# A change to a kernel

A Trainium2 kernel in Tile for eight cores. Each change is traced through the code before it is run; then its result is given, and at the end why.

## The inputs

From the reference program:

~~~python
kernel_name = 'mk_macaron_d1_jaxref_r8_ecfd3b'
~~~

The reference program's inputs, by name, type and shape, before any split over the cores:

~~~text
L0_attn_x: bfloat16 [8, 256, 128]
L0_attn_Wq: bfloat16 [512, 128]
L0_attn_Wk: bfloat16 [512, 128]
L0_attn_Wv: bfloat16 [1024, 128]
L0_attn_Wg: bfloat16 [1024, 128]
L0_attn_Wo: bfloat16 [128, 1024]
L0_attn_gn_weight: bfloat16 [1024]
L0_attn_gn_bias: bfloat16 [1024]
L0_ffn_ln1_g: bfloat16 [128]
L0_ffn_ln1_b: bfloat16 [128]
L0_ffn_w_qkv: bfloat16 [128, 384]
L0_ffn_b_qkv: bfloat16 [384]
L0_ffn_w_o: bfloat16 [128, 128]
L0_ffn_b_o: bfloat16 [128]
L0_ffn_ln2_g: bfloat16 [128]
L0_ffn_ln2_b: bfloat16 [128]
L0_ffn_gate_w: bfloat16 [128, 8]
L0_ffn_gate_b: bfloat16 [8]
L0_ffn_W1: bfloat16 [8, 128, 512]
L0_ffn_b1: bfloat16 [8, 512]
L0_ffn_W2: bfloat16 [8, 512, 128]
L0_ffn_b2: bfloat16 [8, 128]
~~~

## The kernel

This version passes the check below.

~~~python
from types import SimpleNamespace
import numpy as np
import ml_dtypes
import concourse.bass as bass
import concourse.tile as tile
from concourse import mybir
F32 = mybir.dt.float32
BF = mybir.dt.bfloat16
I32 = mybir.dt.int32
AF = mybir.ActivationFunctionType
ALU = mybir.AluOpType
AX = mybir.AxisListType
EPS = 1e-5
LIMIT = 60.0
SC = 8.0 ** -0.5
CF = 0.25
KB = 1.0 / (128.0 * CF)
MESH = ("core_a", "core_b", "hbm")
def input_shard_spec():
    return {"L0_attn_x": (MESH, None, None)}
def _tables():
    p = np.arange(128)
    t = np.arange(256, dtype=np.float64)
    inv = 1.0 / 10000.0 ** ((p % 32) * 2 / 64.0)
    ang = t[None, :] * inv[:, None]
    sgn = np.where(p % 64 < 32, -1.0, 1.0)[:, None]
    tab = np.zeros((128, 4, 2, 2, 256))
    for ot in range(4):
        h = ot * 2 + p // 64
        s = np.log2(1.0 - 2.0 ** (-5.0 - h))
        gq = 2.0 ** (t[None, :] * s[:, None]) / 8.0
        gk = 2.0 ** (-t[None, :] * s[:, None])
        tab[:, ot, 0, 0] = np.cos(ang) * gq
        tab[:, ot, 0, 1] = np.sin(ang) * gq * sgn
        tab[:, ot, 1, 0] = np.cos(ang) * gk
        tab[:, ot, 1, 1] = np.sin(ang) * gk * sgn
    return tab.reshape(128, -1).astype(np.float32).astype(ml_dtypes.bfloat16)
def kernel(tc, ins, outs):
    nc = tc.nc
    out = outs[0]
    I = {k.replace("L0_", ""): v for k, v in ins.items()}
    with tc.sbuf_pool(name="w", bufs=1) as W, tc.sbuf_pool(name="act", bufs=1) as P, \
            tc.sbuf_pool(name="rot", bufs=3) as R2, tc.sbuf_pool(name="hid", bufs=5) as RH, \
            tc.psum_pool(name="pa", bufs=2) as PA, tc.psum_pool(name="pb", bufs=4) as PB:
        cnt = [0]
        def pa(dt=F32):
            cnt[0] += 1
            return PA.tile([128, 1024], dt, tag="A", name=f"pa{cnt[0]}")
        def pb(dt=F32, n=512):
            cnt[0] += 1
            return PB.tile([128, n], dt, tag="B", name=f"pb{cnt[0]}")
        def sb(shape, dt, name):
            cnt[0] += 1
            return P.tile(shape, dt, name=f"{name}_{cnt[0]}")
        def wt(shape, dt, name):
            return W.tile(shape, dt, name=name)
        with tc.manual_schedule():
            body(nc, tc, I, W, R2, RH, pa, pb, sb, wt)
            x3 = body.x3
            every = W.tile([128, 8, 2, 128], BF, name="every")
            with tc.collective(replica_groups=[list(range(8))], shared_outs=[every[:]], sems=2) as cc:
                for a in range(2):
                    cc.remote_dma_broadcast_einops(every[:, :, a, :], x3[:, 128 * a:128 * a + 128],
                                                   remote_sem=cc.sems[a], repeat="R p f -> S p R f")
                for a in range(2):
                    cc.wait_inc(cc.sems[a], 16, acquire=[every[:, :, a, :]])
        nc.sync.dma_start(out=out[:, :, :].rearrange("r (p a) d -> p r a d", a=2), in_=every[:])
def body(nc, tc, I, W, R2, RH, pa, pb, sb, wt):
    V, S, G, T = nc.vector, nc.scalar, nc.gpsimd, nc.tensor
    with tc.manual_schedule():
        S.preload_act_table_set("natural_log_exp_and_others")
        tab_d = nc.inline_tensor(_tables(), name="tab_d")
        x0 = wt([128, 2, 128], BF, "x0")
        vb = wt([128, 8], BF, "vb")
        vg = wt([8, 2, 128], BF, "vg")
        wqkv = wt([128, 384], BF, "wqkv")
        w1 = wt([128, 8, 512], BF, "w1")
        w2 = wt([128, 8, 4, 128], BF, "w2")
        b1b = wt([128, 8, 512], BF, "b1b")
        woTf = wt([128, 128], BF, "woTf")
        wo_f = wt([128, 128], BF, "wo_f")
        gw_b = wt([128, 8], BF, "gw_b")
        gb_bc = wt([128, 8], BF, "gb_bc")
        b2r = wt([8, 128], BF, "b2r")
        nv = wt([128, 8, 128], BF, "nv")
        wqT = wt([128, 2, 2, 512], BF, "wqT")
        wgT = wt([128, 1024], BF, "wgT")
        tab = wt([128, 4, 2, 2, 256], BF, "tab")
        woT = wt([128, 8, 128], BF, "woT")
        def ld(dst, src):
            nc.sync.dma_start(out=dst, in_=src)
        def ldv(c0, name, n=1):
            nc.sync.dma_start(out=vb[:, c0:c0 + n], in_=I[name].rearrange("(c p) -> p c", p=128),
                              allow_slow_non_contiguous=True)
        def ldt(dst, name):
            nc.sync.dma_start_transpose(out=dst, in_=I[name][:, :])
        def ldw1(e, n):
            e = slice(e, e + n)
            nc.sync.dma_start(out=w1[:, e], in_=I["ffn_W1"][e].rearrange("e d f -> d e f"))
        def ldw2(e, n):
            e = slice(e, e + n)
            nc.sync.dma_start(out=w2[:, e], in_=I["ffn_W2"][e].rearrange("e (p j) d -> p e j d", j=4))
        def ldb1(e, n):
            nc.sync.dma_start(out=b1b[:, e:e + n, :].rearrange("p e f -> p (e f)"),
                              in_=I["ffn_b1"][e:e + n].rearrange("e f -> (e f)").rearrange("(o n) -> o n", o=1)
                              .to_broadcast([128, 512 * n]))
        def ldgb():
            nc.sync.dma_start(out=gb_bc[:],
                              in_=I["ffn_gate_b"].rearrange("(o d) -> o d", o=1).to_broadcast([128, 8]))
        def ldtab(ot):
            nc.sync.dma_start(out=tab[:, ot].rearrange("p b c t -> p (b c t)"), in_=tab_d[:, 1024 * ot:1024 * ot + 1024])
        ones = wt([128, 128], BF, "ones")
        m16 = wt([128, 16], BF, "m16")
        ident = wt([128, 128], BF, "ident")
        epsc = wt([128, 2], F32, "epsc")
        warm = wt([128, 512], BF, "warm")
        M4 = wt([128, 4, 128], BF, "M4")
        m4 = wt([128, 4], BF, "m4")
        cen = wt([128, 128], BF, "cen")
        identf = wt([128, 128], F32, "identf")
        cmask = wt([128, 128], BF, "cmask")
        sel = wt([128, 8, 128], BF, "sel")
        ebig = wt([128, 8, 128], BF, "ebig")
        v9s = [wt([128, 2, 16, 9], BF, f"v9_{i}") for i in range(2)]
        safes = [wt([128, 2, 128], BF, f"safe{i}") for i in range(2)]
        V.memset(ones[:], 1.0)
        def c_m16():
            G.affine_select(out=m16[:], in_=ones[:, 0:16], pattern=[[-8, 16]], compare_op=ALU.is_ge, fill=0.0, base=0,
                            channel_multiplier=1)
            G.affine_select(out=m16[:], in_=m16[:], pattern=[[8, 16]], compare_op=ALU.is_ge, fill=0.0, base=7,
                            channel_multiplier=-1)
        def c_id():
            G.affine_select(out=ident[:], in_=ones[:], pattern=[[-1, 128]], compare_op=ALU.is_equal, fill=0.0, base=0,
                            channel_multiplier=1)
        def c_eps():
            V.memset(epsc[:, 0:1], EPS)
            V.memset(epsc[:, 1:2], EPS * EPS)
        def c_warm():
            V.memset(warm[:], 0.0)
        def c_M4():
            V.tensor_reduce(out=m4[:], in_=m16[:].rearrange("p (g j) -> p j g", j=4), axis=AX.X, op=ALU.max)
            V.tensor_copy(M4[:], m4[:].unsqueeze(2).to_broadcast([128, 4, 128]))
        def heat(n):
            if n:
                wp = pb()
                T.matmul(wp[:], lhsT=warm[:, 0:128], rhs=warm[:], start=True, stop=True)
        vc = wt([128, 7], F32, "vc")
        def col(i):
            return vc[:, i:i + 1]
        def c_vb():
            V.tensor_copy(vc[:, 0:5], vb[:, 0:5])
        def c_v9(n):
            G.memset(v9s[n][:], 1.0)
        def c_idf():
            G.tensor_copy(identf[:], ident[:])
        def c_cen():
            G.tensor_scalar_add(cen[:], ident[:], -1.0 / 128)
        def c_lc():
            G.tensor_copy(vc[:, 5:7], vb[:, 5:7])
            G.tensor_scalar_mul(bkb[:], vb[:, 6:7], KB)
            G.tensor_scalar(LC[:], cen[:], col(5), bkb[:], ALU.mult, ALU.add)
        def c_cb(i):
            c = (4, 6, 7)[i]
            G.tensor_copy(cb_[:, i, :], vb[:, c:c + 1].to_broadcast([128, 128]))
        def c_safe(n):
            G.memset(safes[n][:], 0.0)
        def c_gwg():
            G.tensor_scalar_mul(gwg[:], gw_b[:], col(5))
        def c_ebig():
            G.memset(ebig[:], 0.0)
            G.memset(ebig[:].rearrange("p h c -> p (h c)")[:, 0:1024:129], 1.0 / 128)
        def c_sel():
            G.affine_select(out=sel[:], in_=ones[:].unsqueeze(1).to_broadcast([128, 8, 128]),
                            pattern=[[-1, 8], [0, 128]], compare_op=ALU.is_equal, fill=0.0, base=0,
                            channel_multiplier=1)
        def c_cmask():
            G.affine_select(out=cmask[:], in_=ones[:], pattern=[[1, 128]], compare_op=ALU.is_ge, fill=0.0, base=0,
                            channel_multiplier=-1)
        def copy(eng, dst, src, bias=None):
            if eng is S:
                S.copy(dst, src) if bias is None else S.activation(dst, src, AF.Identity, bias=bias)
            else:
                eng.tensor_copy(dst, src) if bias is None else eng.tensor_scalar_add(dst, src, bias)
        w1a = wt([128, 8, 512], BF, "w1a")
        LC = wt([128, 128], BF, "LC")
        bkb = wt([128, 1], F32, "bkb")
        gwg = wt([128, 8], F32, "gwg")
        bobs = wt([128, 264], F32, "bobs")
        bobc, bob, gbb = bobs[:, 0:128], bobs[:, 128:256], bobs[:, 256:264]
        woc = wt([128, 128], BF, "woc")
        cb_ = wt([128, 3, 128], BF, "colb")
        pp = {}
        def w1m(e):
            pp["w1", e] = ps = pb()
            T.matmul(ps[:], lhsT=LC[:], rhs=w1[:, e, :], start=True, stop=True)
        def w1e(e):
            V.scalar_tensor_tensor(w1a[:, e, :], b1b[:, e, :], KB, pp["w1", e][:], ALU.mult, ALU.add)
        def wocm():
            pp["woc"] = ps = pb()
            T.matmul(ps[:, 0:128], lhsT=woTf[:], rhs=cen[:], start=True, stop=True)
        def woce(eng):
            copy(eng, woc[:], pp["woc"][:, 0:128])
        def smallm():
            pp["small"] = ps = pb()
            T.matmul(ps[:, 0:128], lhsT=cb_[:, 0, :], rhs=woc[:], start=True, stop=False)
            T.matmul(ps[:, 0:128], lhsT=cb_[:, 2, :], rhs=cen[:], start=False, stop=True)
            T.matmul(ps[:, 128:256], lhsT=cb_[:, 0, :], rhs=wo_f[:], start=True, stop=False)
            T.matmul(ps[:, 128:256], lhsT=cb_[:, 2, :], rhs=ident[:], start=False, stop=True)
            T.matmul(ps[:, 256:264], lhsT=cb_[:, 1, :], rhs=gw_b[:], start=True, stop=False)
            T.matmul(ps[:, 256:264], lhsT=ident[:], rhs=gb_bc[:], start=False, stop=True)
        def smalle(eng):
            copy(eng, bobs[:], pp["small"][:, 0:264])
        wvT = wt([128, 8, 128], BF, "wvT")
        wow = wt([128, 8, 128], BF, "wow")
        wob = wt([128, 8, 128], BF, "wob")
        gnc = wt([128, 2, 8], F32, "gnc")
        def rotw(w, s, eng):
            o = wqT[:, w, 0, :].rearrange("p (b s i) -> p b s i", s=2, i=32)
            r = wqT[:, w, 1, :].rearrange("p (b s i) -> p b s i", s=2, i=32)
            copy(eng, r[:, :, s, :], o[:, :, 1 - s, :])
        def wvm(half):
            pp["wv", half] = ps = pb()
            for h in range(4):
                T.matmul(ps[:, 128 * h:128 * h + 128], lhsT=nv[:, 4 * half + h, :], rhs=cen[:], start=True, stop=True)
        def wve(half, eng):
            copy(eng, wvT[:, 4 * half:4 * half + 4, :].rearrange("p a b -> p (a b)"), pp["wv", half][:])
        def gnm():
            pp["gn"] = ps = pb(BF, 1024)
            for i in range(2):
                T.transpose(ps[:, 8 * i:8 * i + 8], vg[:, i, :], ident[0:8, 0:8])
        def gne(eng):
            copy(eng, gnc[:].rearrange("p a b -> p (a b)"), pp["gn"][:, 0:16])
        def wosc(i, k, eng):
            hs = slice(4 * k, 4 * k + 4)
            dst = (wow, wob)[i]
            eng.tensor_tensor(out=dst[:, hs], in0=woT[:, hs],
                              in1=gnc[:, i, hs].unsqueeze(2).to_broadcast([128, 4, 128]), op=ALU.mult)
        def stats(xt, mv, a):
            st = sb([128, 6], F32, "st")
            V.bn_stats(out=st[:], in_=xt[:, a, :])
            V.bn_aggr(out=mv[:, a, :], in_=st[:])
        def rstd(dst, src, scale=1.0, bias=None):
            l = sb([128, src.shape[-1]], F32, "l")
            S.activation(l[:], src, AF.Ln, bias=epsc[:, 0:1] if bias is None else bias, scale=scale)
            S.activation(dst, l[:], AF.Exp, scale=-0.5)
        shared = {"PT": sb([128, 2, 2, 16, 128], BF, "PT"), "q4": sb([128, 2, 4, 128], BF, "q4")}
        def ffn(xin, n, last):
            q_ = lambda a: slice(128 * a, 128 * a + 128)
            mv = sb([128, 2, 2], F32, "mv")
            r2 = sb([128, 2], F32, "r2")
            r1 = sb([128, 2], F32, "r1")
            h = sb([128, 2, 128], BF, "h")
            hT = sb([128, 256], BF, "hT")
            hp, qp = {}, {}
            qs = sb([128, 256], BF, "qs")
            kT = sb([128, 256], BF, "kT")
            q4 = shared["q4"]
            xp = sb([128, 2, 128], F32, "xp")
            v9 = v9s[n]
            def st(a):
                stats(xin, mv, a)
            def rl2(a):
                rstd(r2[:, a:a + 1], mv[:, a, 1:2], 1.0 + EPS, epsc[:, 1:2])
            def rl1():
                rstd(r1[:], mv[:, :, 1])
            def hn(a):
                V.tensor_scalar(h[:, a, :], xin[:, a, :], mv[:, a, 0:1], r2[:, a:a + 1], ALU.subtract, ALU.mult)
            def ht(a):
                hp[a] = pb(BF, 1024)
                T.transpose(hp[a][:, 0:128], h[:, a, :], ident[:])
            def hte(a, eng):
                if eng is S:
                    S.activation(hT[:, q_(a)], hp[a][:, 0:128], AF.Identity, bias=col(1), scale=col(0))
                else:
                    V.tensor_scalar(hT[:, q_(a)], hp[a][:, 0:128], col(0), col(1), ALU.mult, ALU.add)
            def mask_q(a, eng):
                eng.tensor_tensor(out=q4[:, a], in0=M4[:], in1=qs[:, q_(a)].unsqueeze(1).to_broadcast([128, 4, 128]),
                                  op=ALU.mult)
            def qm(a):
                qp[a] = pb()
                T.matmul(qp[a][:, 0:128], lhsT=wqkv[:, 0:128], rhs=hT[:, q_(a)], start=True, stop=True)
            def km(a):
                if a == 0:
                    qp["k"] = pa()
                T.matmul(qp["k"][:, 512 * a:512 * a + 128], lhsT=wqkv[:, 128:256], rhs=hT[:, q_(a)], start=True,
                         stop=True)
            def vm(a):
                if a == 0:
                    qp["v"] = pa()
                T.matmul(qp["v"][:, 512 * a:512 * a + 128], lhsT=hT[:, q_(a)], rhs=wqkv[:, 256:384], start=True,
                         stop=True)
            def xpv(a, eng):
                eng.tensor_scalar(xp[:, a, :], xin[:, a, :], mv[:, a, 0:1], r1[:, a:a + 1], ALU.subtract, ALU.mult)
            def qe(a, eng):
                copy(eng, qs[:, q_(a)], qp[a][:, 0:128], col(2))
            def ke(a, eng):
                copy(eng, kT[:, q_(a)], qp["k"][:, 512 * a:512 * a + 128])
            def ve(a, eng):
                copy(eng, v9[:, a, :, 0:8], qp["v"][:, 512 * a:512 * a + 128].rearrange("p (h d) -> p h d", d=8))
            PT = shared["PT"]
            on = sb([128, 2, 128], BF, "on")
            safe = safes[n]
            fl = sb([128, 1], I32, "fl")
            xpc = sb([128, 2, 128], F32, "xpc")
            bx = sb([128, 2, 128], F32, "bx")
            sps = {}
            def sc(c):
                a, hg, kt = c // 4, (c // 2) % 2, c % 2
                sps[c] = sp = pa()
                for i in range(2):
                    g = 2 * hg + i
                    ps = slice(32 * g, 32 * g + 32)
                    T.matmul(sp[:, 512 * i:512 * i + 512], lhsT=kT[ps, q_(kt)],
                             rhs=q4[ps, a].rearrange("p h q -> p (h q)"), start=True, stop=True)
            def ex(c):
                a, hg, kt = c // 4, (c // 2) % 2, c % 2
                S.activation(PT[:, kt, a, 8 * hg:8 * hg + 8, :].rearrange("p h q -> p (h q)"), sps[c][:], AF.Exp,
                             scale=SC)
            avs = {}
            def av(a, hg):
                if hg == 0:
                    avs[a] = pb()
                v = avs[a][:, 0:144].rearrange("p (h c) -> p h c", c=9)
                for i in range(8 * hg, 8 * hg + 8):
                    for kt in range(2):
                        T.matmul(v[:, i, :], lhsT=PT[:, kt, a, i, :], rhs=v9[:, kt, i, :], start=(kt == 0),
                                 stop=(kt == 1))
            def avn(a, hg):
                v = avs[a][:, 0:144].rearrange("p (h c) -> p h c", c=9)
                hs = slice(8 * hg, 8 * hg + 8)
                rc = sb([128, 8], F32, "rcf")
                V.reciprocal(rc[:], v[:, hs, 8])
                V.tensor_tensor(out=on[:, a, 64 * hg:64 * hg + 64].rearrange("p (h c) -> p h c", c=8),
                                in0=v[:, hs, 0:8], in1=rc[:].unsqueeze(2).to_broadcast([128, 8, 8]), op=ALU.mult)
            def select(a, hs):
                V.copy_predicated(on[:, a, hs], fl[:, 0:1].to_broadcast([128, hs.stop - hs.start]), safe[:, a, hs])
            bd = {}
            def bound1():
                aq = sb([128, 2], F32, "aq")
                V.tensor_reduce(out=aq[:, 0:1], in_=qs[:], axis=AX.X, op=ALU.max, apply_absolute_value=True)
                V.tensor_reduce(out=aq[:, 1:2], in_=kT[:], axis=AX.X, op=ALU.max, apply_absolute_value=True)
                bd["pr"] = sb([128, 128], BF, "pr")
                V.tensor_scalar(bd["pr"][:], ones[:], aq[:, 0:1], aq[:, 1:2], ALU.mult, ALU.mult)
            def bound2m():
                bd["bp"] = bp = pb()
                T.matmul(bp[:, 0:16], lhsT=bd["pr"][:], rhs=m16[:], start=True, stop=True)
            def bound2e():
                bm = sb([128, 1], F32, "bm")
                V.tensor_reduce(out=bm[:], in_=bd["bp"][:, 0:16], axis=AX.X, op=ALU.max)
                V.tensor_scalar(fl[:], bm[:], LIMIT / SC, None, ALU.is_gt)
            def fallback():
                rv = nc.values_load(fl[0:1, 0:1], min_val=0, max_val=1)
                with tc.If(rv != 0):
                    with tc.For_i(0, 16) as hd:
                        sp = pb()
                        tp = pb(BF, 1024)
                        km = R2.tile([128, 256], BF, name="km")
                        V.tensor_tensor(out=km[:], in0=kT[:], in1=m16[:, bass.ds(hd, 1)].to_broadcast([128, 256]),
                                        op=ALU.mult)
                        for a in range(2):
                            T.matmul(sp[:, 0:256], lhsT=qs[:, q_(a)], rhs=km[:], start=True, stop=True)
                            nm = R2.tile([128, 1], F32, name="nm")
                            V.tensor_reduce(out=nm[:], in_=sp[:, 0:256], axis=AX.X, op=ALU.max, negate=True)
                            V.tensor_scalar_mul(nm[:], nm[:], SC)
                            pe = R2.tile([128, 256], BF, name="pe")
                            S.activation(pe[:], sp[:, 0:256], AF.Exp, bias=nm[:], scale=SC)
                            for kt in range(2):
                                T.transpose(tp[:, q_(kt)], pe[:, q_(kt)], ident[:])
                            pt = R2.tile([128, 256], BF, name="pts")
                            V.tensor_copy(pt[:], tp[:, 0:256])
                            avp = sp[:, 256:265]
                            for kt in range(2):
                                T.matmul(avp, lhsT=pt[:, q_(kt)],
                                         rhs=v9[:, kt, bass.ds(hd, 1), :].rearrange("p h c -> p (h c)"),
                                         start=(kt == 0), stop=(kt == 1))
                            rc = R2.tile([128, 1], F32, name="rc")
                            V.reciprocal(rc[:], sp[:, 264:265])
                            V.tensor_scalar_mul(safe[:, a, bass.ds(hd * 8, 8)], sp[:, 256:264], rc[:])
            oT = sb([128, 256], BF, "oT")
            yT, hf, hb = {}, {}, {}
            ops = {}
            def o_T(a):
                ops[a] = pb(BF, 1024)
                T.transpose(ops[a][:, 0:128], on[:, a, :], ident[:])
            def o_e(a, eng):
                copy(eng, oT[:, q_(a)], ops[a][:, 0:128])
            def xpc_(a, eng):
                eng.tensor_tensor(out=xpc[:, a, :], in0=xp[:, a, :], in1=bobc, op=ALU.add)
            def bx_(eng):
                eng.tensor_tensor(out=bx[:], in0=xp[:], in1=bob.unsqueeze(1).to_broadcast([128, 2, 128]), op=ALU.add)
                eng.tensor_scalar_mul(bx[:], bx[:], 0.5)
                eng.tensor_tensor(out=bx[:], in0=bx[:], in1=xin[:], op=ALU.add)
            def y_0(a):
                yT[a] = pb()
                T.matmul(yT[a][:, 0:128], lhsT=xpc[:, a, :], rhs=identf[:], start=True, stop=False)
            def y_T(a):
                T.matmul(yT[a][:, 0:128], lhsT=woc[:], rhs=oT[:, q_(a)], start=False, stop=True)
            sy, ys = {}, {}
            def sq(a, eng):
                sy[a] = sb([128, 128], BF, "sqy")
                if eng is S:
                    S.activation(sy[a][:], yT[a][:, 0:128], AF.Square)
                else:
                    ys[a] = sb([128, 128], F32, "ys")
                    V.tensor_copy(ys[a][:], yT[a][:, 0:128])
                    V.tensor_tensor(out=sy[a][:], in0=ys[a][:], in1=ys[a][:], op=ALU.mult)
            def sumsq(a):
                T.matmul(yT[a][:, 128:256], lhsT=ones[:], rhs=sy[a][:], start=True, stop=True)
            rb = {}
            def rs(a):
                rb[a] = sb([128, 128], F32, "rb")
                rstd(rb[a][:], yT[a][:, 128:256], 1.0 / 128)
            def hfe(a):
                hf[a] = sb([128, 128], F32, "hf")
                V.tensor_tensor(out=hf[a][:], in0=yT[a][:, 0:128], in1=rb[a][:], op=ALU.mult)
            def hbe(a, eng):
                hb[a] = sb([128, 128], BF, "hb")
                copy(eng, hb[a][:], hf[a][:], CF)
            lp, ew, acc = {}, {}, sb([128, 2, 128], F32, "acc")
            def gate_mm(a):
                lp[a] = pb()
                T.matmul(lp[a][:, 256:264], lhsT=hf[a][:], rhs=gwg[:], start=True, stop=True)
            gt, ge = {}, {}
            def gate1(a):
                gt[a] = sb([128, 16], F32, "lg")
                V.tensor_tensor(out=gt[a][:, 0:8], in0=lp[a][:, 256:264], in1=gbb, op=ALU.add)
                V.max(out=gt[a][:, 8:16], in_=gt[a][:, 0:8])
                ge[a] = sb([128, 10], F32, "eg")
                V.tensor_scalar(ge[a][:], gt[a][:, 0:10], gt[a][:, 8:9], None, ALU.subtract)
            def gexp(a):
                S.activation(ge[a][:], ge[a][:], AF.Exp)
            def gate2(a):
                em = sb([128, 8], F32, "em")
                V.scalar_tensor_tensor(em[:], gt[a][:, 0:8], gt[a][:, 9:10], ge[a][:, 0:8], ALU.is_ge, ALU.mult)
                den = sb([128, 1], F32, "den")
                V.tensor_scalar(den[:], ge[a][:, 9:10], 2.0, 2.0, ALU.mult, ALU.add)
                rd = sb([128, 1], F32, "rd")
                V.reciprocal(rd[:], den[:])
                ew[a] = sb([128, 8], F32, "ew")
                V.tensor_scalar_mul(ew[a][:], em[:], rd[:])
            ewT = {}
            def base1(a):
                T.transpose(lp[a][0:8, 128:256], ew[a][:], identf[:])
            def base1e(a, eng):
                ewT[a] = sb([8, 128], BF, "ewT")
                if eng is S:
                    S.mul(ewT[a][:], lp[a][0:8, 128:256], 2.0)
                else:
                    eng.tensor_scalar_mul(ewT[a][:], lp[a][0:8, 128:256], 2.0)
            def base2(a):
                T.matmul(lp[a][:, 0:128], lhsT=oT[:, q_(a)], rhs=wo_f[:], start=True, stop=False)
                T.matmul(lp[a][:, 0:128], lhsT=ewT[a][:], rhs=b2r[:], start=False, stop=True)
            def base2e(a):
                V.scalar_tensor_tensor(acc[:, a, :], lp[a][:, 0:128], 0.5, bx[:, a, :], ALU.mult, ALU.add)
            up, hid, dn = {}, {}, {}
            def up_(a, u):
                up[a, u] = p = pa()
                for i in range(2):
                    for j in range(4):
                        T.matmul(p[:, 512 * i + 128 * j:512 * i + 128 * j + 128],
                                 lhsT=w1a[:, 2 * u + i, :].rearrange("p (c j) -> p j c", j=4)[:, j, :], rhs=hb[a][:],
                                 start=True, stop=True)
                hid[a, u] = RH.tile([128, 2, 512], BF, name="hid")
            def act(a, u, split):
                hflat = hid[a, u][:].rearrange("p e f -> p (e f)")
                if split:
                    S.activation(hid[a, u][:, 0, :], up[a, u][:, 0:512], AF.Relu)
                    V.tensor_scalar_max(hid[a, u][:, 1, :], up[a, u][:, 512:1024], 0.0)
                else:
                    S.activation(hflat, up[a, u][:], AF.Relu)
            def dn_(a, u):
                dn[a, u] = p = pb()
                for i in range(2):
                    for j in range(4):
                        T.matmul(p[:, q_(i)], lhsT=hid[a, u][:, i, 128 * j:128 * j + 128], rhs=w2[:, 2 * u + i, j, :],
                                 start=(j == 0), stop=(j == 3))
            res = acc if not last else wt([128, 256], BF, "mine")
            def comb(a, e):
                dst = acc[:, a, :]
                if last and e == 7:
                    dst = res[:, q_(a)]
                V.scalar_tensor_tensor(dst, dn[a, e // 2][:, q_(e % 2)], ew[a][:, e:e + 1], acc[:, a, :], ALU.mult,
                                       ALU.add)
            return SimpleNamespace(**locals())
        def retention(x1):
            h = sb([128, 2, 128], BF, "rh")
            hT = sb([128, 256], BF, "rhT")
            mv = sb([128, 2, 2], F32, "rmv")
            rr = sb([128, 2], F32, "rrr")
            qk = sb([128, 4, 2, 256], BF, "qk")
            vt = sb([128, 2, 8, 128], BF, "vt")
            sg = sb([128, 8, 256], BF, "sg")
            ST = sb([128, 8, 3, 128], BF, "ST")
            sqo = sb([128, 8, 256], BF, "sqo")
            og = sb([128, 8, 256], BF, "og")
            u = sb([128, 8, 256], BF, "u")
            x2 = sb([128, 2, 128], F32, "x2")
            hp = {}
            def st(a):
                stats(x1, mv, a)
            def ln(a):
                rstd(rr[:, a:a + 1], mv[:, a, 1:2])
            def hn(a):
                V.tensor_scalar(h[:, a, :], x1[:, a, :], mv[:, a, 0:1], rr[:, a:a + 1], ALU.subtract, ALU.mult)
            def ht(a):
                hp[a] = pb(BF, 1024)
                T.transpose(hp[a][:, 0:128], h[:, a, :], ident[:])
            def hte(a, eng):
                copy(eng, hT[:, a:256:2], hp[a][:, 0:128])
            tmps, rps, sps = {}, {}, {}
            def rotm(ot, w):
                rps[ot, w] = ps = pb()
                for c in range(2):
                    T.matmul(ps[:, 256 * c:256 * c + 256], lhsT=wqT[:, w, c, 128 * ot:128 * ot + 128], rhs=hT[:],
                             start=True, stop=True)
            def rotv(ot, w):
                if ot not in tmps:
                    tmps[ot] = sb([128, 2, 2, 256], BF, "rtmp")
                V.tensor_tensor(out=tmps[ot][:, w], in0=rps[ot, w][:].rearrange("p (c t) -> p c t", c=2),
                                in1=tab[:, ot, w], op=ALU.mult)
            def rota(ot, w, eng):
                eng.tensor_tensor(out=qk[:, ot, w], in0=tmps[ot][:, w, 0, :], in1=tmps[ot][:, w, 1, :], op=ALU.add)
            gps, vps = {}, {}
            def gm(i):
                gps[i] = ps = pb()
                for k in range(2):
                    T.matmul(ps[:, 256 * k:256 * k + 256], lhsT=wgT[:, 256 * i + 128 * k:256 * i + 128 * k + 128],
                             rhs=hT[:], start=True, stop=True)
            def ge(i):
                S.activation(sg[:, 2 * i:2 * i + 2, :].rearrange("p a t -> p (a t)"), gps[i][:], AF.Silu)
            def vm(c, a):
                vps[c, a] = ps = pb()
                T.matmul(ps[:], lhsT=hT[:, 128 * a:128 * a + 128],
                         rhs=wvT[:, 4 * c:4 * c + 4, :].rearrange("p a b -> p (a b)"), start=True, stop=True)
            def ve(c, a, eng):
                copy(eng, vt[:, a, 4 * c:4 * c + 4, :].rearrange("p a b -> p (a b)"), vps[c, a][:])
            def score(ot):
                ps = pa()
                for i in range(2):
                    rs_ = slice(64 * i, 64 * i + 64)
                    T.matmul(ps[:, 512 * i:512 * i + 256], lhsT=qk[rs_, ot, 1, 0:128], rhs=qk[rs_, ot, 0, :],
                             start=True, stop=True)
                for i in range(2):
                    rs_ = slice(64 * i, 64 * i + 64)
                    T.matmul(ps[:, 512 * i + 256:512 * i + 384], lhsT=qk[rs_, ot, 1, 128:256],
                             rhs=qk[rs_, ot, 0, 128:256], start=True, stop=True)
                sps[ot] = ps[:].rearrange("p (h b t) -> p h b t", h=2, b=4)
            def mask(ot, eng):
                dst = ST[:, 2 * ot:2 * ot + 2, 0:3:2, :]
                if eng is V:
                    V.tensor_tensor(out=dst, in0=sps[ot][:, :, 0:3:2, :],
                                    in1=cmask[:].unsqueeze(1).unsqueeze(1).to_broadcast([128, 2, 2, 128]), op=ALU.mult)
                else:
                    S.copy(dst, sps[ot][:, :, 0:3:2, :])
                    for i in range(2):
                        G.affine_select(out=ST[:, 2 * ot + i, 0:3:2, :], in_=ST[:, 2 * ot + i, 0:3:2, :],
                                        pattern=[[0, 2], [1, 128]], compare_op=ALU.is_ge, fill=0.0, base=0,
                                        channel_multiplier=-1)
            def offd(ot, eng):
                copy(eng, ST[:, 2 * ot:2 * ot + 2, 1, :], sps[ot][:, :, 1, :])
            ops = {}
            def outp(ot):
                ps = pb()
                for i in range(2):
                    hd = 2 * ot + i
                    T.matmul(ps[:, 256 * i:256 * i + 256], lhsT=vt[:, 0, hd, :],
                             rhs=ST[:, hd, 0:2, :].rearrange("p a t -> p (a t)"), start=True, stop=True)
                    T.matmul(ps[:, 256 * i + 128:256 * i + 256], lhsT=vt[:, 1, hd, :], rhs=ST[:, hd, 2, :],
                             start=False, stop=True, skip_group_check=True)
                ops[ot] = ps
            def square(ot):
                ps = ops[ot]
                S.activation(sqo[:, 2 * ot:2 * ot + 2, :].rearrange("p a t -> p (a t)"), ps[:], AF.Square)
            def ogm(ot):
                ps = ops[ot]
                V.tensor_tensor(out=og[:, 2 * ot:2 * ot + 2, :].rearrange("p a t -> p (a t)"), in0=ps[:],
                                in1=sg[:, 2 * ot:2 * ot + 2, :].rearrange("p a t -> p (a t)"), op=ALU.mult)
            pvs, r8s, prs = {}, {}, {}
            def var(half, k):
                if k == 0:
                    pvs[half] = pb()
                for hd in (4 * half + 2 * k, 4 * half + 2 * k + 1):
                    T.matmul(pvs[half][:, 0:256], lhsT=ebig[:, hd, :], rhs=sqo[:, hd, :], start=(hd == 4 * half),
                             stop=(hd == 4 * half + 3))
            def rnorm(half):
                lv = sb([128, 256], F32, "lv")
                S.activation(lv[:], pvs[half][:, 0:256], AF.Ln, bias=epsc[:, 0:1])
                r8s[half] = r8 = sb([128, 256], BF, "r8")
                S.activation(r8[:], lv[:], AF.Exp, scale=-0.5)
            def bcast(half):
                prs[half] = pr = pa()
                for k in range(4):
                    T.matmul(pr[:, 256 * k:256 * k + 256], lhsT=sel[:, 4 * half + k, :], rhs=r8s[half][:], start=True,
                             stop=True)
            def unorm(half, k):
                pr = prs[half]
                hs = slice(4 * half + 2 * k, 4 * half + 2 * k + 2)
                V.tensor_tensor(out=u[:, hs, :].rearrange("p a t -> p (a t)"),
                                in0=og[:, hs, :].rearrange("p a t -> p (a t)"),
                                in1=pr[:, 512 * k:512 * k + 512], op=ALU.mult)
            yp = [None, None]
            def proj(a, bias, q):
                fst = yp[a] is None
                if fst:
                    yp[a] = pb()
                srcs, wts = (sg, wob) if bias else (u, wow)
                for hd in (2 * q, 2 * q + 1):
                    T.matmul(yp[a][:, 0:128], lhsT=srcs[:, hd, a:256:2], rhs=wts[:, hd, :], start=fst,
                             stop=not bias and hd == 7)
                    fst = False
            def fin(a):
                V.tensor_add(x2[:, a, :], yp[a][:, 0:128], x1[:, a, :])
            return SimpleNamespace(**locals())
        A = ffn(x0, 0, False)
        R = retention(A.acc)
        B = ffn(R.x2, 1, True)
        body.x3 = B.res
        c_warm()
        heat(1)
        c_id()
        c_idf()
        c_eps()
        ld(x0[:], I["attn_x"][0].rearrange("(p a) d -> p a d", a=2))
        c_cen()
        c_m16()
        A.st(0)
        A.rl2(0)
        c_M4()
        A.hn(0)
        heat(1)
        A.ht(0)
        heat(1)
        heat(1)
        heat(1)
        ldv(0, "ffn_ln1_g")
        ldv(6, "ffn_ln2_b")
        ldv(2, "ffn_b_qkv", 3)
        ld(wqkv[:], I["ffn_w_qkv"][:, :])
        ldv(5, "ffn_ln2_g")
        ldv(7, "ffn_b_o")
        ldv(1, "ffn_ln1_b")
        ldw1(0, 4)
        ld(wo_f[:], I["ffn_w_o"][:, :])
        ldgb()
        ldb1(0, 4)
        ldt(woTf[:], "ffn_w_o")
        ldw1(6, 2)
        ldt(wqT[:, 0, 0, :], "attn_Wq")
        ld(nv[:], I["attn_Wv"].rearrange("(a p) i -> p a i", p=128))
        ld(gw_b[:], I["ffn_gate_w"][:, :])
        ldw2(0, 4)
        ldw1(4, 2)
        ldb1(4, 2)
        ldt(wgT[:], "attn_Wg")
        ld(vg[:, 1, :], I["attn_gn_bias"].rearrange("(a b) -> a b", b=128))
        ldb1(6, 2)
        ldtab(0)
        ldt(woT[:], "attn_Wo")
        ld(vg[:, 0, :], I["attn_gn_weight"].rearrange("(a b) -> a b", b=128))
        ldtab(2)
        ldw2(4, 4)
        ld(b2r[:], I["ffn_b2"][:, :])
        ldtab(3)
        ldt(wqT[:, 1, 0, :], "attn_Wk")
        ldtab(1)
        c_cb(0)
        c_cb(2)
        c_lc()
        c_safe(0)
        c_v9(0)
        A.st(1)
        A.rl2(1)
        A.rl1()
        A.hn(1)
        A.ht(1)
        heat(1)
        c_vb()
        A.hte(0, V)
        A.hte(1, S)
        A.km(0)
        A.qm(0)
        A.qm(1)
        A.vm(0)
        heat(1)
        A.km(1)
        A.vm(1)
        A.xpv(1, V)
        A.qe(1, S)
        A.ke(0, S)
        A.ve(1, S)
        A.ke(1, S)
        A.ve(0, S)
        A.mask_q(1, G)
        c_cb(1)
        A.qe(0, V)
        A.xpv(0, V)
        A.mask_q(0, V)
        A.bound1()
        heat(1)
        A.sc(0)
        A.ex(0)
        A.sc(1)
        heat(1)
        w1m(1)
        A.ex(1)
        heat(1)
        w1m(0)
        A.sc(2)
        wocm()
        woce(V)
        A.ex(2)
        heat(1)
        w1e(0)
        w1e(1)
        A.sc(3)
        A.ex(3)
        A.av(0, 0)
        A.sc(4)
        A.avn(0, 0)
        A.ex(4)
        smallm()
        A.bound2m()
        heat(1)
        smalle(V)
        A.sc(5)
        A.av(0, 1)
        A.sc(6)
        heat(1)
        A.ex(5)
        A.avn(0, 1)
        A.bound2e()
        A.fallback()
        A.select(0, slice(0, 128))
        A.xpc_(0, G)
        A.bx_(G)
        c_gwg()
        A.xpc_(1, G)
        rotw(1, 1, G)
        c_v9(1)
        A.sc(7)
        A.o_T(0)
        A.o_e(0, V)
        heat(1)
        A.y_0(0)
        A.y_T(0)
        A.sq(0, V)
        w1m(3)
        w1m(4)
        A.sumsq(0)
        w1e(3)
        A.ex(6)
        A.ex(7)
        A.rs(0)
        A.hfe(0)
        A.hbe(0, V)
        A.av(1, 0)
        A.avn(1, 0)
        A.select(1, slice(0, 64))
        A.y_0(1)
        w1m(2)
        w1e(4)
        A.up_(0, 0)
        A.av(1, 1)
        heat(1)
        A.avn(1, 1)
        A.select(1, slice(64, 128))
        w1e(2)
        A.o_T(1)
        A.gate_mm(0)
        A.gate1(0)
        A.gexp(0)
        A.act(0, 0, 0)
        w1m(5)
        w1m(7)
        A.o_e(1, V)
        A.y_T(1)
        A.up_(0, 1)
        A.act(0, 1, 0)
        w1e(5)
        A.gate2(0)
        A.sq(1, V)
        w1m(6)
        A.up_(0, 2)
        A.sumsq(1)
        A.base1(0)
        A.rs(1)
        A.base1e(0, S)
        A.act(0, 2, 0)
        A.dn_(0, 1)
        w1e(6)
        w1e(7)
        A.up_(0, 3)
        A.dn_(0, 0)
        A.hfe(1)
        A.base2(0)
        A.base2e(0)
        A.gate_mm(1)
        A.gate1(1)
        A.hbe(1, V)
        A.comb(0, 0)
        A.comb(0, 1)
        A.act(0, 3, 0)
        A.gexp(1)
        A.dn_(0, 3)
        A.up_(1, 0)
        A.act(1, 0, 0)
        A.dn_(0, 2)
        A.comb(0, 2)
        A.gate2(1)
        A.comb(0, 3)
        A.comb(0, 4)
        A.up_(1, 1)
        A.base1(1)
        A.act(1, 1, 0)
        A.base1e(1, V)
        A.comb(0, 5)
        A.dn_(1, 0)
        A.up_(1, 2)
        A.base2(1)
        gnm()
        A.act(1, 2, 0)
        A.up_(1, 3)
        A.dn_(1, 1)
        gne(S)
        A.comb(0, 6)
        A.comb(0, 7)
        A.base2e(1)
        rotw(0, 0, G)
        c_sel()
        wosc(1, 0, G)
        wosc(1, 1, G)
        c_safe(1)
        c_ebig()
        rotw(0, 1, G)
        wosc(0, 0, G)
        c_cmask()
        wosc(0, 1, G)
        A.comb(1, 0)
        A.comb(1, 1)
        A.comb(1, 2)
        A.comb(1, 3)
        R.st(0)
        A.act(1, 3, 0)
        R.ln(0)
        A.dn_(1, 2)
        A.comb(1, 4)
        A.comb(1, 5)
        R.hn(0)
        wvm(1)
        A.dn_(1, 3)
        rotw(1, 0, V)
        A.comb(1, 6)
        A.comb(1, 7)
        R.st(1)
        heat(1)
        heat(1)
        R.ln(1)
        wve(1, V)
        R.hn(1)
        R.ht(0)
        wvm(0)
        heat(1)
        R.hte(0, V)
        heat(1)
        heat(1)
        R.ht(1)
        R.hte(1, S)
        heat(1)
        R.rotm(0, 1)
        R.gm(2)
        wve(0, S)
        S.preload_act_table_set("silu_and_others")
        R.rotm(0, 0)
        R.ge(2)
        R.rotv(0, 1)
        R.rotv(0, 0)
        R.rota(0, 0, G)
        R.rota(0, 1, V)
        R.rotm(1, 1)
        R.gm(0)
        R.ge(0)
        R.rotm(1, 0)
        R.rotm(2, 0)
        R.gm(1)
        R.ge(1)
        R.vm(0, 0)
        R.score(0)
        R.ve(0, 0, S)
        R.rotv(1, 1)
        R.rotv(1, 0)
        R.rota(1, 1, G)
        R.rota(1, 0, G)
        R.gm(3)
        R.vm(0, 1)
        R.ge(3)
        R.ve(0, 1, S)
        R.rotv(2, 0)
        R.mask(0, V)
        R.offd(0, V)
        R.rota(2, 0, V)
        S.preload_act_table_set("natural_log_exp_and_others")
        R.rotm(2, 1)
        R.rotv(2, 1)
        R.rota(2, 1, G)
        R.vm(1, 0)
        R.rotm(3, 1)
        R.score(1)
        R.vm(1, 1)
        R.ve(1, 0, S)
        R.rotv(3, 1)
        R.mask(1, V)
        R.offd(1, S)
        R.rotm(3, 0)
        R.score(2)
        R.offd(2, V)
        R.rotv(3, 0)
        R.rota(3, 0, G)
        R.outp(0)
        R.square(0)
        R.ve(1, 1, S)
        R.outp(1)
        R.mask(2, V)
        R.ogm(0)
        R.rota(3, 1, V)
        R.var(0, 0)
        R.outp(2)
        R.square(1)
        R.var(0, 1)
        R.rnorm(0)
        R.score(3)
        R.mask(3, V)
        R.ogm(1)
        R.proj(0, 1, 0)
        R.proj(0, 1, 1)
        R.bcast(0)
        R.offd(3, S)
        R.square(2)
        R.outp(3)
        R.square(3)
        R.var(1, 0)
        R.var(1, 1)
        R.rnorm(1)
        R.proj(0, 1, 2)
        R.proj(1, 1, 0)
        R.proj(1, 1, 1)
        R.proj(0, 1, 3)
        R.unorm(0, 0)
        R.unorm(0, 1)
        R.bcast(1)
        R.ogm(3)
        R.ogm(2)
        R.proj(0, 0, 0)
        R.proj(0, 0, 1)
        R.unorm(1, 0)
        R.proj(0, 0, 2)
        R.proj(1, 1, 2)
        R.proj(1, 1, 3)
        R.proj(1, 0, 0)
        R.proj(1, 0, 1)
        R.unorm(1, 1)
        R.proj(0, 0, 3)
        R.proj(1, 0, 2)
        R.proj(1, 0, 3)
        R.fin(0)
        R.fin(1)
        heat(1)
        heat(1)
        heat(1)
        B.st(0)
        B.rl2(0)
        B.st(1)
        B.rl2(1)
        B.rl1()
        B.hn(0)
        B.ht(0)
        B.hn(1)
        B.ht(1)
        B.hte(0, V)
        B.xpv(0, G)
        B.hte(1, V)
        heat(1)
        B.qm(0)
        B.km(0)
        heat(1)
        B.qm(1)
        B.km(1)
        heat(1)
        B.vm(0)
        B.vm(1)
        B.ke(1, S)
        B.ke(0, S)
        B.ve(1, S)
        B.ve(0, S)
        B.qe(1, S)
        B.mask_q(1, G)
        B.qe(0, V)
        B.mask_q(0, V)
        B.sc(0)
        B.ex(0)
        B.sc(1)
        B.ex(1)
        B.xpc_(0, V)
        B.bound1()
        heat(1)
        B.sc(2)
        B.ex(2)
        B.bound2m()
        B.sc(3)
        B.av(0, 0)
        B.avn(0, 0)
        B.ex(3)
        B.sc(4)
        B.bound2e()
        B.fallback()
        B.av(0, 1)
        B.avn(0, 1)
        B.select(0, slice(0, 128))
        B.ex(4)
        B.sc(6)
        B.sc(5)
        B.ex(6)
        B.ex(5)
        B.o_T(0)
        B.y_0(0)
        B.o_e(0, V)
        B.y_T(0)
        heat(1)
        B.sq(0, V)
        B.sumsq(0)
        B.rs(0)
        B.av(1, 0)
        B.avn(1, 0)
        B.hfe(0)
        B.hbe(0, V)
        heat(1)
        B.sc(7)
        B.ex(7)
        B.gate_mm(0)
        B.up_(0, 0)
        B.gate1(0)
        B.gexp(0)
        B.act(0, 0, 0)
        B.av(1, 1)
        B.up_(0, 1)
        B.act(0, 1, 0)
        B.xpv(1, V)
        B.xpc_(1, V)
        B.avn(1, 1)
        B.select(1, slice(64, 128))
        B.select(1, slice(0, 64))
        B.bx_(G)
        B.y_0(1)
        B.o_T(1)
        B.o_e(1, V)
        B.up_(0, 2)
        B.y_T(1)
        B.gate2(0)
        B.dn_(0, 0)
        B.act(0, 2, 0)
        B.sq(1, V)
        B.base1(0)
        B.sumsq(1)
        B.base1e(0, V)
        B.rs(1)
        B.hfe(1)
        B.hbe(1, V)
        B.up_(0, 3)
        B.base2(0)
        B.dn_(0, 1)
        B.act(0, 3, 0)
        B.gate_mm(1)
        B.up_(1, 0)
        B.act(1, 0, 0)
        B.base2e(0)
        B.comb(0, 0)
        B.comb(0, 1)
        B.gate1(1)
        B.comb(0, 2)
        B.gexp(1)
        B.gate2(1)
        B.comb(0, 3)
        B.up_(1, 3)
        B.dn_(0, 3)
        B.up_(1, 1)
        B.dn_(0, 2)
        B.act(1, 1, 0)
        B.act(1, 3, 0)
        B.base1(1)
        B.base1e(1, V)
        B.comb(0, 4)
        B.comb(0, 5)
        B.dn_(1, 0)
        B.base2(1)
        B.base2e(1)
        B.comb(0, 6)
        B.comb(1, 0)
        B.up_(1, 2)
        B.act(1, 2, 0)
        B.dn_(1, 1)
        B.dn_(1, 3)
        B.dn_(1, 2)
        B.comb(0, 7)
        heat(1)
        B.comb(1, 1)
        B.comb(1, 2)
        B.comb(1, 3)
        B.comb(1, 4)
        B.comb(1, 5)
        B.comb(1, 6)
        B.comb(1, 7)
        heat(1)
        heat(1)
~~~

## The check

Each version is built for the chip and then run in the instruction-level simulator with its race detector on. The run must end, and the outputs must be finite and agree with the reference within bounds. A version can fail by a data race, a semaphore race, a deadlock, NaN or inf, wrong values, a read of memory that it has not written, or a refusal by the build. The simulator fills memory that was never written with NaN and refuses most reads of bytes that still belong to an earlier tile. Tile gives a tile its slot at its first write; tiles of one tag take their slots in the order in which the code first writes them, while other ready work may be reordered; a deadlock over slots is found when the kernel is built.

## Change 1, to the kernel above

~~~diff
--- before.py
+++ after.py
@@ -10,6 +10,7 @@
 AF = mybir.ActivationFunctionType
 ALU = mybir.AluOpType
 AX = mybir.AxisListType
+ET = mybir.EngineType
 EPS = 1e-5
 LIMIT = 60.0
 SC = 8.0 ** -0.5
@@ -349,13 +350,13 @@
                 V.tensor_reduce(out=bm[:], in_=bd["bp"][:, 0:16], axis=AX.X, op=ALU.max)
                 V.tensor_scalar(fl[:], bm[:], LIMIT / SC, None, ALU.is_gt)
             def fallback():
-                rv = nc.values_load(fl[0:1, 0:1], min_val=0, max_val=1)
+                rv = nc.values_load(fl[0:1, 0:1], engines=(ET.Activation, ET.PE, ET.DVE), min_val=0, max_val=1)
                 with tc.If(rv != 0):
-                    with tc.For_i(0, 16) as hd:
+                    for hd in range(16):
                         sp = pb()
                         tp = pb(BF, 1024)
                         km = R2.tile([128, 256], BF, name="km")
-                        V.tensor_tensor(out=km[:], in0=kT[:], in1=m16[:, bass.ds(hd, 1)].to_broadcast([128, 256]),
+                        V.tensor_tensor(out=km[:], in0=kT[:], in1=m16[:, hd:hd + 1].to_broadcast([128, 256]),
                                         op=ALU.mult)
                         for a in range(2):
                             T.matmul(sp[:, 0:256], lhsT=qs[:, q_(a)], rhs=km[:], start=True, stop=True)
@@ -371,11 +372,11 @@
                             avp = sp[:, 256:265]
                             for kt in range(2):
                                 T.matmul(avp, lhsT=pt[:, q_(kt)],
-                                         rhs=v9[:, kt, bass.ds(hd, 1), :].rearrange("p h c -> p (h c)"),
+                                         rhs=v9[:, kt, hd, :],
                                          start=(kt == 0), stop=(kt == 1))
                             rc = R2.tile([128, 1], F32, name="rc")
                             V.reciprocal(rc[:], sp[:, 264:265])
-                            V.tensor_scalar_mul(safe[:, a, bass.ds(hd * 8, 8)], sp[:, 256:264], rc[:])
+                            V.tensor_scalar_mul(safe[:, a, 8 * hd:8 * hd + 8], sp[:, 256:264], rc[:])
             oT = sb([128, 256], BF, "oT")
             yT, hf, hb = {}, {}, {}
             ops = {}
~~~

### Trace

1. Diff hunks.
 - Hunk 1 adds the module name `ET = mybir.EngineType`.
 - Hunk 2 gives `values_load` the list `engines=(ET.Activation, ET.PE, ET.DVE)`. It turns `tc.For_i(0, 16)` into Python `range(16)`, and the `m16` column becomes `m16[:, hd:hd + 1]`.
 - Hunk 3 makes the moving operand `v9[:, kt, hd, :]` and the output `safe[:, a, 8 * hd:8 * hd + 8]`. Tags touched: "B" (4 PSUM slots) and km, nm, pe, pts, rc (3 slots each).

2. `ET` is bound at import from `mybir`, which already supplies dtypes and activation types. It is read only when `fallback()` runs, long after binding. No local in `ffn` is called `ET`. This name is closed.

3. Does any engine outside the list have work inside the If? The body contains `V.tensor_tensor`, `T.matmul`, `V.tensor_reduce`, `V.tensor_scalar_mul`, `S.activation`, `T.transpose`, `V.tensor_copy` and `V.reciprocal`. Those are DVE, PE and Activation only. No `G.` and no `nc.sync` line stands there. The dynamic loop, whose back edge is an all-engine barrier, has gone with its `hd` register, so nothing inside needs Pool or SP to hold the condition.

4. Who writes `fl` before the load? `V.tensor_scalar(fl[:], bm[:], LIMIT / SC, None, ALU.is_gt)` in `bound2e`, called directly before `fallback()` in both A and B. All 128 partitions get 0 or 1, since `bd["bp"]` sums over partitions with an all-rows `pr` stationary. `fl[0:1, 0:1]` is int32 in SBUF, and the three loads read the same word, so the three engines branch alike.

5. Are the static indices equal to the dynamic ones? For hd=0: `m16[:, 0:1]`, `v9[:, kt, 0, :]` of [128, 9], `safe[:, a, 0:8]`. For hd=7: column 7, `safe` 56:64. For hd=15: `m16[:, 15:16]` of 16 columns, v9 head 15 of 16, `safe` 120:128 of 128. The moving operand has 9 columns, matching `avp = sp[:, 256:265]`. bf16 rows of 9 elements start 18 bytes apart, a multiple of 2, which meets the element alignment the Trainium skill's SBUF page asks for.

6. Can 32 tiles of tag "B" lock up four slots? In A, before the fallback, `avs[0]` is last read by `avn(0, 1)`, `bp` by `bound2e`, and `small` by `smalle`; no tile that a later line reads is held. Head 0 takes two slots, head 1 two, and head 2 waits for head 0's last reads: `safe` for `sp`, `pt` for `tp`. Those precede it in code.
 In B, `avs[0]` stays live because `B.av(0, 1)` and its normalisation come after the fallback. Three slots remain: head 0 uses two, `sp` of head 1 takes the third, and `tp` of head 1 waits for a head-0 release. Its first writer is the transpose of head 1, after the head-0 reads in program order. Heads 7 and 15 repeat this with no tile carried across heads.

7. The rotating SBUF tags: `km` has one tile per head, the others two. With three slots, `nm` of head 1, a=1 is the fourth and reuses the slot of head 0, a=0, whose last reader is its `S.activation`. That activation waits only on earlier work. The slot sizes stay as they were.

8. Do the PSUM groups still give the right sums? For a=0, the score matmul starts and stops in `sp[:, 0:256]`; `avp` then starts at kt=0 and accumulates at kt=1 in the same bank. For a=1 the next `start=True` clears bits of closed groups only, and the Trainium skill's PSUM page says bits are cleared and not data. The rewrite of `sp[:, 0:256]` touches columns whose readers Tile has recorded.

9. With Pool and SP outside the branch, what can they touch? `safe` is zeroed by `c_safe` on Pool before the If, and `select` on DVE reads it after, so a skipped branch leaves zeros rather than NaN. Pool's later `xpc_`, `bx_`, `rotw` and `c_v9(1)` use xp, xpc, bx, wqT and `v9s[1]`; A's branch uses `v9s[0]`, qs, kT and m16. In B, the Pool `bx_(G)` is likewise disjoint. How semaphore counts are evened across a skipped branch is not printed.

10. Forecast: the riskiest access is the three-engine branch. It is closed by the body's engine list in step 3 and by the common word `fl[0:1, 0:1]`. Remaining doubt lies in the builder's treatment of a partial-engine If. No fault is established, so a pass is expected.

Verdict before the run: it passes the check (chance of passing: 80 in 100).

### Result

The version deadlocked.

~~~text
concourse.bass_interp.DeadlockException: Deadlock detected!
Tile pb259_1688 (needed by I-1687, BassTileConditionalBlock from kernel.py::354) is waiting for a slot of tag 'B' of pool 'pb' (bufs=4); only 1 of that tag's slots is held (by pb255_1648), but this control-flow block can't start until as many are free as its body uses.
If the tiles on a line above must be live at the same time, raise bufs= for their tag or give some of them another tag.
Core 0, ins I-2232, InstMatmult from kernel.py::327 deadlocked waiting for instruction I-1687, BassTileConditionalBlock from kernel.py::354 to start in instruction I-2232
Core 0, ins I-2233, InstMatmult from kernel.py::327 deadlocked waiting for instruction I-2232, InstMatmult from kernel.py::327 to start in instruction I-2233
Core 0, ins I-2234, InstMatmult from kernel.py::327 deadlocked waiting for instruction I-2233, InstMatmult from kernel.py::327 to start in instruction I-2234
Core 0, ins I-2237, InstMatmult from kernel.py::327 deadlocked waiting for instruction I-2233, InstMatmult from /op
~~~

## Trying a fix

The block `I-1687` is the If of the second `fallback()`. Its body now writes 32 tiles of tag "B", where the loop body wrote two, so `for hd in range(16)` likely raised its demand from two slots to all four. The message says that the block starts only when as many are free as its body uses; `pb255_1648` holds one. Counting names back from `pb259_1688` gives 258 `bm`, 257 `sc(4)`, 256 `rcf`, 255 `avs[0]` of `B.av(0, 0)`. `B.av(0, 1)`, likely `I-2232`, and `B.avn(0, 1)` still use it after the block, so each waits for the other. The last line is cut. One repair is to end `avs[0]` before the block. Moving these two calls keeps the unrolling; A already has that order.

~~~diff
--- before.py
+++ after.py
@@ -1013,7 +1013,7 @@
         B.sc(4)
         B.bound2e()
-        B.fallback()
         B.av(0, 1)
         B.avn(0, 1)
+        B.fallback()
         B.select(0, slice(0, 128))
         B.ex(4)
~~~

`B.av(0, 1)` needs `PT` from `ex(2)` and `ex(3)`, both already issued, and `select` still follows both `avn` and the fallback. With `avs[0]` and `bp` read out, all four slots of tag "B" can come free before the If, as in A. The open `pa` tile of `sc(4)` has another tag. The remaining risk is the branch without Pool and SP, which the deadlock hid; it looks small, so a pass is likely. Chance of passing: 88 in 100.

The patched version passed the check.

The run confirms that four slots of tag "B" can be free once both calls stand before `B.fallback()`, and that the three-engine branch passes the check; the patched version was not run on a chip. The patch cures the fault for the check and keeps all of change 1. It gives up issuing the second half of `av(0, ...)` and its normalisation after the branch. Moving `B.av(0, 0)` and `B.avn(0, 0)` behind the fallback instead is another place, untested.

## Why change 1 failed

The rule that decides is the message's own: a control-flow block starts only when as many slots are free as its body uses, so releases inside the body do not count towards its start. Before the change the `tc.For_i` body was written once and created two tag-B tiles, which fitted beside the live `avs[0]`. A's fallback was protected in the failing version too, because `A.av(0, 1)` and `A.avn(0, 1)` precede it.

On a chip. The build stops while the instructions are being ordered, so no program exists and nothing reaches a chip.

The trace in hindsight. Step 6 went wrong. It found the right tile: "In B, `avs[0]` stays live because `B.av(0, 1)` and its normalisation come after the fallback", and it counted 32 tiles and three remaining slots correctly. It then let the branch take slots one at a time, so that "`tp` of head 1 waits for a head-0 release". That was never tested against a block that needs its slots free when it starts.

Setting the body's demand of four beside the calls on either side of `B.fallback()` would have shown the conflict. Step 10 named the three-engine branch as the riskiest access, but the message does not concern engines, and the patched version passes with the engine list unchanged. The counts for the rotating SBUF tags in step 7 hold.

To carry over. When a control-flow block comes to use more tiles of a tag, as when a loop inside a `tc.If` is unrolled with its tiles allocated in the body, compare the slots the whole block uses, up to `bufs`, with those left free by tiles that are live across the block. Do not count slots released within it.
